# Reordered attention rounds and an earlier, re-timed preparation schedule for the expert mixture

A Trainium2 kernel in raw Bass, reviewed for correctness before it was run.

## The reference

~~~python
import numpy as np
import jax
import jax.numpy as jnp
def _softmax(x, axis=-1):
    return jax.nn.softmax(x, axis=axis)
def _gelu(x):
    return jax.nn.gelu(x, approximate=True)
def _silu(x):
    return jax.nn.silu(x)
def _sigmoid(x):
    return jax.nn.sigmoid(x)
def _layernorm(x, axis=-1, eps=1e-05):
    m = jnp.mean(x, axis=axis, keepdims=True)
    v = jnp.var(x, axis=axis, keepdims=True)
    return (x - m) / jnp.sqrt(v + eps)
def _scatter_add(tgt, idx, src, axis=0):
    return tgt.at[idx].add(src)
def _segment_sum(src, seg, n):
    return jax.ops.segment_sum(src, seg, n)
kernel_name = 'mk_hybrid_d1_jaxref_r8_65cbdb'
def setup_inputs(seed: int=0):
    np.random.seed(seed)
    _w = jnp.asarray
    def _L0_attn_a_setup():
        import jax, jax.numpy as jnp
        import numpy as np
        from math import sqrt
        HEADS = 16
        DIM_HEAD = 64
        BETA = 1.0 / sqrt(DIM_HEAD)
        key = jax.random.key(seed)
        k1, k2, k3 = jax.random.split(key, 3)
        b, n, dim = (2, 256, 128)
        inner = HEADS * DIM_HEAD
        x = jax.random.normal(k1, (b, n, dim), dtype=jnp.float32)
        W_qk = jax.random.normal(k2, (dim, 2 * inner), dtype=jnp.float32) * 0.02
        W_out = jax.random.normal(k3, (inner, dim), dtype=jnp.float32) * 0.02
        return {'x': x, 'W_qk': W_qk, 'W_out': W_out}
    _L0_attn_a_in = _L0_attn_a_setup()
    def _L0_attn_b_setup():
        import jax, jax.numpy as jnp
        import numpy as np
        D_MODEL = 128
        EXPAND = 2
        INNER = D_MODEL * EXPAND
        D_STATE = 64
        K = 3
        BSZ = 2
        SEQ = 512
        key = jax.random.key(seed)
        ks = jax.random.split(key, 12)
        s = 0.02
        def w(k, shape):
            return jax.random.normal(k, shape, jnp.float32) * s
        return {'x': jax.random.normal(ks[0], (BSZ, SEQ, D_MODEL), jnp.float32), 'W_in': w(ks[1], (D_MODEL, 2 * INNER)), 'b_in': jnp.zeros((2 * INNER,), jnp.float32), 'conv_w': w(ks[2], (INNER, K)), 'conv_b': jnp.zeros((INNER,), jnp.float32), 'W_dt': w(ks[3], (INNER, D_STATE)), 'b_dt': jnp.zeros((D_STATE,), jnp.float32), 'W_B': w(ks[4], (INNER, D_STATE)), 'b_B': jnp.zeros((D_STATE,), jnp.float32), 'W_C': w(ks[5], (INNER, D_STATE)), 'b_C': jnp.zeros((D_STATE,), jnp.float32), 'W_si': w(ks[6], (D_STATE, INNER)), 'b_si': jnp.zeros((INNER,), jnp.float32), 'D': jnp.ones((INNER,), jnp.float32), 'W_out': w(ks[7], (INNER, D_MODEL)), 'b_out': jnp.zeros((D_MODEL,), jnp.float32)}
    _L0_attn_b_in = _L0_attn_b_setup()
    def _L0_ffn_setup():
        import jax, jax.numpy as jnp
        import numpy as np
        B, S, D = (2, 256, 128)
        I = 64
        E = 16
        TOP_K = 2
        def _mlp(x, wg, wu, wd):
            return jnp.einsum('bsi,id->bsd', jax.nn.silu(x @ wg) * (x @ wu), wd)
        key = jax.random.key(seed)
        ks = jax.random.split(key, 10)
        sc_d = 1.0 / np.sqrt(D)
        sc_i = 1.0 / np.sqrt(I)
        return {'x': jax.random.normal(ks[0], (B, S, D), dtype=jnp.float32), 'gate_w': jax.random.normal(ks[1], (D, E), dtype=jnp.float32) * sc_d, 'gate_b': jnp.zeros((E,), dtype=jnp.float32), 'shared_wg': jax.random.normal(ks[2], (D, I), dtype=jnp.float32) * sc_d, 'shared_wu': jax.random.normal(ks[3], (D, I), dtype=jnp.float32) * sc_d, 'shared_wd': jax.random.normal(ks[4], (I, D), dtype=jnp.float32) * sc_i, 'experts_wg': jax.random.normal(ks[5], (E, D, I), dtype=jnp.float32) * sc_d, 'experts_wu': jax.random.normal(ks[6], (E, D, I), dtype=jnp.float32) * sc_d, 'experts_wd': jax.random.normal(ks[7], (E, I, D), dtype=jnp.float32) * sc_i}
    _L0_ffn_in = _L0_ffn_setup()
    _d = {'L0_attn_a_x': _L0_attn_a_in['x'], 'L0_attn_a_W_qk': _L0_attn_a_in['W_qk'], 'L0_attn_a_W_out': _L0_attn_a_in['W_out'], 'L0_attn_b_W_in': _L0_attn_b_in['W_in'], 'L0_attn_b_b_in': _L0_attn_b_in['b_in'], 'L0_attn_b_conv_w': _L0_attn_b_in['conv_w'], 'L0_attn_b_conv_b': _L0_attn_b_in['conv_b'], 'L0_attn_b_W_dt': _L0_attn_b_in['W_dt'], 'L0_attn_b_b_dt': _L0_attn_b_in['b_dt'], 'L0_attn_b_W_B': _L0_attn_b_in['W_B'], 'L0_attn_b_b_B': _L0_attn_b_in['b_B'], 'L0_attn_b_W_C': _L0_attn_b_in['W_C'], 'L0_attn_b_b_C': _L0_attn_b_in['b_C'], 'L0_attn_b_W_si': _L0_attn_b_in['W_si'], 'L0_attn_b_b_si': _L0_attn_b_in['b_si'], 'L0_attn_b_D': _L0_attn_b_in['D'], 'L0_attn_b_W_out': _L0_attn_b_in['W_out'], 'L0_attn_b_b_out': _L0_attn_b_in['b_out'], 'L0_ffn_gate_w': _L0_ffn_in['gate_w'], 'L0_ffn_gate_b': _L0_ffn_in['gate_b'], 'L0_ffn_shared_wg': _L0_ffn_in['shared_wg'], 'L0_ffn_shared_wu': _L0_ffn_in['shared_wu'], 'L0_ffn_shared_wd': _L0_ffn_in['shared_wd'], 'L0_ffn_experts_wg': _L0_ffn_in['experts_wg'], 'L0_ffn_experts_wu': _L0_ffn_in['experts_wu'], 'L0_ffn_experts_wd': _L0_ffn_in['experts_wd']}
    _x0 = _d['L0_attn_a_x']
    _d['L0_attn_a_x'] = jax.random.normal(jax.random.fold_in(jax.random.key(seed), 1), (2, 1024, 128), dtype=_x0.dtype)
    del _x0
    return _d
def reference(L0_attn_a_x, L0_attn_a_W_qk, L0_attn_a_W_out, L0_attn_b_W_in, L0_attn_b_b_in, L0_attn_b_conv_w, L0_attn_b_conv_b, L0_attn_b_W_dt, L0_attn_b_b_dt, L0_attn_b_W_B, L0_attn_b_b_B, L0_attn_b_W_C, L0_attn_b_b_C, L0_attn_b_W_si, L0_attn_b_b_si, L0_attn_b_D, L0_attn_b_W_out, L0_attn_b_b_out, L0_ffn_gate_w, L0_ffn_gate_b, L0_ffn_shared_wg, L0_ffn_shared_wu, L0_ffn_shared_wd, L0_ffn_experts_wg, L0_ffn_experts_wu, L0_ffn_experts_wd):
    def _L0_attn_a_ref(x, W_qk, W_out):
        import jax, jax.numpy as jnp
        import numpy as np
        from math import sqrt
        HEADS = 16
        DIM_HEAD = 64
        BETA = 1.0 / sqrt(DIM_HEAD)
        b, n, _ = x.shape
        qk = x @ W_qk
        q, k = jnp.split(qk, 2, axis=-1)
        q = q.reshape(b, n, HEADS, DIM_HEAD).transpose(0, 2, 1, 3)
        k = k.reshape(b, n, HEADS, DIM_HEAD).transpose(0, 2, 1, 3)
        scores = jnp.einsum('bhid,bhjd->bhij', q * BETA, k)
        mask_value = -jnp.finfo(scores.dtype).max
        causal_mask = jnp.triu(jnp.ones((n, n), dtype=bool), k=1)
        scores = jnp.where(causal_mask, mask_value, scores)
        attn = jax.nn.softmax(scores, axis=-1)
        out = jnp.einsum('bhij,bhjd->bhid', attn, k)
        out = out.transpose(0, 2, 1, 3).reshape(b, n, HEADS * DIM_HEAD)
        return out @ W_out
    def _L0_attn_b_ref(x, W_in, b_in, conv_w, conv_b, W_dt, b_dt, W_B, b_B, W_C, b_C, W_si, b_si, D, W_out, b_out):
        import jax, jax.numpy as jnp
        import numpy as np
        D_MODEL = 128
        EXPAND = 2
        INNER = D_MODEL * EXPAND
        D_STATE = 64
        K = 3
        BSZ = 2
        SEQ = 512
        bsz, seq_len, _ = x.shape
        inner = W_in.shape[1] // 2
        k = conv_w.shape[1]
        xz = x @ W_in + b_in
        x_main, gate = (xz[..., :inner], xz[..., inner:])
        lhs = jnp.transpose(x_main, (0, 2, 1))
        rhs = conv_w[:, None, :]
        conv = jax.lax.conv_general_dilated(lhs, rhs, window_strides=(1,), padding=[(k - 1, 0)], dimension_numbers=('NCH', 'OIH', 'NCH'), feature_group_count=inner)
        x_main = jnp.transpose(conv, (0, 2, 1)) + conv_b
        x_main = jax.nn.silu(x_main)
        dt = jax.nn.sigmoid(x_main @ W_dt + b_dt)
        Bm = x_main @ W_B + b_B
        Cm = x_main @ W_C + b_C
        def step(state, inp):
            dt_t, B_t, C_t = inp
            state = (1.0 - dt_t) * state + dt_t * B_t
            return (state, C_t * state)
        xs = (jnp.moveaxis(dt, 1, 0), jnp.moveaxis(Bm, 1, 0), jnp.moveaxis(Cm, 1, 0))
        state0 = jnp.zeros((bsz, dt.shape[-1]), x.dtype)
        _, y = jax.lax.scan(step, state0, xs)
        y = jnp.moveaxis(y, 0, 1)
        mu = jnp.mean(y, axis=-1, keepdims=True)
        var = jnp.var(y, axis=-1, keepdims=True)
        y = (y - mu) * jax.lax.rsqrt(var + 1e-05)
        y = y @ W_si + b_si
        y = y + D * x_main
        y = y * jax.nn.sigmoid(gate)
        return y @ W_out + b_out
    def _L0_ffn_ref(x, gate_w, gate_b, shared_wg, shared_wu, shared_wd, experts_wg, experts_wu, experts_wd):
        import jax, jax.numpy as jnp
        import numpy as np
        B, S, D = (2, 256, 128)
        I = 64
        E = 16
        TOP_K = 2
        def _mlp(x, wg, wu, wd):
            return jnp.einsum('bsi,id->bsd', jax.nn.silu(x @ wg) * (x @ wu), wd)
        router_logits = jax.nn.sigmoid(x @ gate_w + gate_b)
        expert_values, expert_indices = jax.lax.top_k(router_logits, k=TOP_K)
        expert_values = expert_values / jnp.sum(expert_values, axis=-1, keepdims=True)
        hg = jnp.einsum('bsd,edi->bsei', x, experts_wg)
        hu = jnp.einsum('bsd,edi->bsei', x, experts_wu)
        all_outputs = jnp.einsum('bsei,eid->bsed', jax.nn.silu(hg) * hu, experts_wd)
        selected = jnp.take_along_axis(all_outputs, expert_indices[..., None], axis=2)
        expert_weighted = jnp.sum(expert_values[..., None] * selected, axis=2)
        return x + _mlp(x, shared_wg, shared_wu, shared_wd) + expert_weighted
    x = L0_attn_a_x
    x = x + _L0_attn_a_ref(_layernorm(x, axis=-1), L0_attn_a_W_qk, L0_attn_a_W_out)
    x = x + _L0_ffn_ref(_layernorm(x, axis=-1), L0_ffn_gate_w, L0_ffn_gate_b, L0_ffn_shared_wg, L0_ffn_shared_wu, L0_ffn_shared_wd, L0_ffn_experts_wg, L0_ffn_experts_wu, L0_ffn_experts_wd)
    x = x + _L0_attn_b_ref(_layernorm(x, axis=-1), L0_attn_b_W_in, L0_attn_b_b_in, L0_attn_b_conv_w, L0_attn_b_conv_b, L0_attn_b_W_dt, L0_attn_b_b_dt, L0_attn_b_W_B, L0_attn_b_b_B, L0_attn_b_W_C, L0_attn_b_b_C, L0_attn_b_W_si, L0_attn_b_b_si, L0_attn_b_D, L0_attn_b_W_out, L0_attn_b_b_out)
    x = x + _L0_ffn_ref(_layernorm(x, axis=-1), L0_ffn_gate_w, L0_ffn_gate_b, L0_ffn_shared_wg, L0_ffn_shared_wu, L0_ffn_shared_wd, L0_ffn_experts_wg, L0_ffn_experts_wu, L0_ffn_experts_wd)
    return x
_drawn_inputs = setup_inputs
def setup_inputs(seed=0):
    import zlib
    import numpy as np
    out = dict(_drawn_inputs(seed))
    spreads = {'L0_attn_b_b_in': (0.0, 0.8),
     'L0_attn_b_conv_b': (0.0, 0.592),
     'L0_attn_b_b_dt': (0.0, 2.0),
     'L0_attn_b_b_B': (0.0, 0.996),
     'L0_attn_b_b_C': (0.0, 1.556),
     'L0_attn_b_b_si': (0.0, 0.449),
     'L0_attn_b_D': (1.0, 0.6),
     'L0_attn_b_b_out': (0.0, 0.1),
     'L0_ffn_gate_b': (0.0, 0.1)}
    factors = {'L0_attn_b_W_in': 8.0,
     'L0_attn_b_conv_w': 8.0,
     'L0_attn_b_W_dt': 30.704,
     'L0_attn_b_W_B': 8.0,
     'L0_attn_b_W_C': 8.0,
     'L0_attn_b_W_si': 2.975}
    for name, (base, spread) in spreads.items():
        noise = np.random.default_rng([zlib.crc32(name.encode()), seed]).standard_normal(out[name].shape)
        drawn = base * np.exp(spread * noise) if base else spread * noise
        out[name] = jnp.asarray(drawn.astype(out[name].dtype))
    for name, factor in factors.items():
        out[name] = (out[name] * factor).astype(out[name].dtype)
    return out
~~~

## The kernel before

This version passed the check below.

Parts that the change does not touch are left out, as marked.

~~~python
from contextlib import ExitStack
import concourse.bass as bass
from concourse import mybir
FP32 = mybir.dt.float32
F32R = mybir.dt.float32r
BF16 = mybir.dt.bfloat16
I32 = mybir.dt.int32
ALU = mybir.AluOpType
ACT = mybir.ActivationFunctionType
AX = mybir.AxisListType
P = 128
BATCH, SEQ, D = 2, 1024, 128
TOKENS = BATCH * SEQ
TILES = TOKENS // P
BANK = 512
GROUPS = TOKENS // BANK
PER = BANK // P
EPS = 1e-5
HEADS, DH = 16, 64
PAIRS = HEADS // 2
QT = SEQ // P
BETA = DH ** -0.5
MASKED = -3.0e38
EXPERTS, INTER = 16, 64
STEPS = EXPERTS // 2 + 1
INNER, STATE, TAPS = 256, 64, 3
# ... lines 27 to 31 left out
class Scope:
# ... lines 33 to 39 left out
    def sb(self, name, shape, dt=FP32):
        return self.stack.enter_context(self.nc.sbuf_tensor(f"{self.tag}_{name}", shape, dt))
    def ps(self, name, n=1):
        banks = [self.stack.enter_context(self.nc.psum_tensor(f"{self.tag}_{name}{i}", [P, BANK], FP32))
                 for i in range(n)]
        return banks if n > 1 else banks[0]
    def sem(self, name):
        return self.stack.enter_context(self.nc.semaphore(f"{self.tag}_{name}"))
# ... lines 48 to 60 left out
def layernorm_transposed(nc, s, k, load, banks, xn, sync_first, vector_first, gpsimd_work):
    EARLY = GROUPS // BATCH
# ... lines 63 to 69 left out
    inverted = s.sem("inverted")
    transposed, high, low = s.sem("transposed"), s.sem("high"), s.sem("low")
    def grp(t, n):
        return t[:, n * PER:(n + 1) * PER, :]
# ... lines 74 to 86 left out
    def low_part(dve, n):
        dve.wait_ge(high, n + 1)
        c = slice(n * BANK, (n + 1) * BANK)
        dve.tensor_tensor(k.xlo[:, c], tp[n % EARLY][:, :], k.xhi[:, c].bitcast(FP32), ALU.subtract).then_inc(low, 1)
    with nc.Block() as block:
        @block.sync
# ... lines 93 to 97 left out
            gpsimd_work(pool)
        @block.vector
        def _(dve):
            count = [0]
            def statistics(n):
                dve.wait_ge(x_loaded[n], 16)
                count[0] = row_statistics(dve, grp(stats, n), grp(moments, n), grp(k.x, n), small, count[0], varied)
            def invert(n):
                dve.wait_ge(rooted, n + 1)
                dve.reciprocal(cols(rstd, n), cols(sd, n)).then_inc(inverted, 1)
            for n in range(EARLY):
                statistics(n)
            for n in range(EARLY):
                invert(n)
                norm(dve, n)
            for n in range(EARLY, GROUPS):
                statistics(n)
            vector_first(dve)
            for n in range(EARLY):
                low_part(dve, n)
            for n in range(EARLY, GROUPS):
                invert(n)
        @block.scalar
        def _(act):
            act.wait_ge(k.ident_made, 2)
            for n in range(GROUPS):
                act.wait_ge(varied, n + 1)
                act.activation(cols(sd, n), grp(moments, n)[:, :, 1], ACT.Sqrt, bias=k.eps[:, :]).then_inc(rooted, 1)
            for n in range(EARLY):
                high_part(act, n)
        @block.tensor
        def _(pe):
            for n in range(EARLY):
                turn(pe, n)
    def later(piece):
        def issue(eng):
            for n in range(EARLY, GROUPS):
                piece(eng, n)
        return issue
    return later(norm), later(turn), later(high_part), later(low_part), low
HALF = QT // 2
UNITS = PAIRS * BATCH
SLOTS = [[(0, 0, 4)], [(1, 1, 4), (3, 3, 4)], [(2, 2, 4), (6, 6, 8)], [(0, 4, 8)], [(1, 4, 8)], [(2, 4, 8)],
         [(3, 4, 8)], [(4, 4, 8)], [(5, 5, 8), (7, 7, 8)]]
NSLOT = len(SLOTS)
MAX_FILLS = [[(0, 0, 1, 0), (1, 0, 2, P)], [(3, 0, 4, 0)], [(2, 0, 3, 0)], [(4, 0, 4, 0)], [(5, 0, 4, 0)],
             [(6, 4, 7, 0)], [(6, 0, 4, 0)], [(7, 0, 4, 0)], [(4, 4, 5, 0), (5, 4, 6, P)], [(7, 4, 8, 0)]]
NMAX = len(MAX_FILLS)
BURSTS = [[(0, 0), (1, 0), (2, 0), (1, 1)], [(3, 0), (2, 1)], [(4, 0)], [(5, 0), (6, 0)], [(7, 0), (8, 0), (8, 1)]]
NBURST = len(BURSTS)
ROUNDS = [[("S", 0)], [("S", 1), ("M", 0), ("S", 2), ("M", 1)], [("S", 3), ("M", 2), ("S", 4), ("M", 3), ("M", 4)],
          [("S", 5), ("M", 5), ("S", 6), ("M", 6), ("M", 7)], [("M", 8), ("S", 7), ("M", 9), ("S", 8)]]
FIRST_OF_HALF = {0: 0, 1: 1}
BURST_OF = [max(r for r, b in enumerate(BURSTS) if any(s == slot for s, _ in b)) for slot in range(NSLOT)]
SUM_NEEDS = [1, 0, 1, 2, 4, 2, 5, 6, 7, 8, 8]
NSUM = len(SUM_NEEDS)
HALF_SUMS = [4, NSUM]
SUMMED_AT = [1, 2, 5, 4, 4, 6, 7, 8, 10]
def ring_uses():
    uses = [("K", 0, 0), ("Q", 0, 0), ("T", 0, 0)] + [("M", 0, m) for m in range(NMAX)] + [("K", 1, 0)]
    for unit in range(UNITS):
        more = unit + 1 < UNITS
        for r, row in enumerate(ROUNDS):
            if r == 0 and more:
                uses.append(("T", unit + 1, 0))
            uses += [(what, unit if what == "S" else unit + 1, n) for what, n in row if what == "S" or more]
            if r == 0 and more:
                uses.append(("Q", unit + 1, 0))
            if r == NBURST - 1 and unit + 2 < UNITS:
                uses.append(("K", unit + 2, 0))
    return uses
def attention(nc, k, w_qk, load_x, load_w_out):
    uses = ring_uses()
    number = {use: i for i, use in enumerate(uses)}
    with Scope(nc, "at") as s:
        def two(name, dt=F32R):
            return [s.sb(f"{name}{u}", [P, SEQ], dt) for u in range(2)]
        qh, ql, kh, kl, m_rows = two("qh"), two("ql"), two("kh"), two("kl"), two("m_rows")
        probs = s.sb("probs", [P, 2, NSLOT * BANK])
        sums = k.x[:, :, :].rearrange("p t d -> p (t d)").rearrange("p (l q) -> p l q", l=2)
        k_nat = [s.sb(f"k_nat{u}", [P, QT, P]) for u in range(3)]
        k_t = k.room[:, 0:SEQ]
        w_raw = s.sb("w_raw", [P, 2, P])
        w_hi = [s.sb(f"w_hi{i}", [P, 2, P], F32R) for i in range(2)]
        w_lo = [s.sb(f"w_lo{i}", [P, 2, P], F32R) for i in range(2)]
        inv = [s.sb(f"inv{h}", [P, BANK]) for h in range(2)]
        half_max = s.sb("half_max", [P, 2, QT, 2])
        row_max = s.sb("row_max", [P, 2, DH])
        neg_pick = s.sb("neg_pick", [P, QT])
        ones_r = s.sb("ones_r", [P, P], F32R)
        ones = s.sb("ones", [P, DH])
        eye2, mask2 = s.sb("eye2", [P, 2, P], BF16), s.sb("mask2", [P, 2, P], BF16)
        after_query = s.sb("after_query", [P, BANK])
        ring = [s.stack.enter_context(nc.psum_tensor(f"at_ring{i}", [P, 2, BANK], FP32)) for i in range(3)]
        out_ps, misc = s.ps("out"), s.ps("misc")
        consts, cleared = s.sem("consts"), s.sem("cleared")
        w_loaded, w_split = s.sem("w_loaded"), s.sem("w_split")
        proj_ready, hi_done, kt_done = s.sem("proj_ready"), s.sem("hi_done"), s.sem("kt_done")
        k_low, q_low = s.sem("k_low"), s.sem("q_low")
        knat_ps_ready, knat_done = s.sem("knat_ps_ready"), s.sem("knat_done")
        max_ready, max_taken, row_max_done = s.sem("max_ready"), s.sem("max_taken"), s.sem("row_max_done")
        rows_ps_ready, rows_done = s.sem("rows_ps_ready"), s.sem("rows_done")
# ... lines 200 to 206 left out
        def pair_free(pe, what, unit, n=0):
            at = number[(what, unit, n)] - 3
            if at < 0:
                return
            before, u, m = uses[at]
            if before == "S":
                pe.wait_ge(exp_done, NSLOT * u + m + 1)
# ... lines 214 to 223 left out
        def part(slot, seg, a, b):
            at = at_slot(slot, seg) - P * SLOTS[slot][seg][1]
            return probs[:, :, at + a * P:at + b * P]
        def keys_low(eng, unit):
            eng.wait_ge(hi_done, 2 * unit + 1)
# ... lines 229 to 265 left out
        with nc.Block() as block:
# ... lines 267 to 274 left out
            def _(pool):
                def add_up(unit, n):
# ... lines 277 to 304 left out
                    elif n == 9:
                        done = more(5, 8, 8, 0)
                    else:
                        done = more(7, 8, 8, 1)
                    done.then_inc(summed, 1)
# ... lines 310 to 317 left out
            def _(act):
# ... lines 319 to 356 left out
                for unit in range(UNITS):
                    more = unit + 1 < UNITS
                    for r, row in enumerate(ROUNDS):
                        if r == 0 and more:
                            natural_keys(unit + 1)
# ... lines 362 to 374 left out
            def _(dve):
# ... lines 376 to 380 left out
                def maxima(unit, m):
                    dve.wait_ge(max_ready, 2 * (NMAX * unit + m) + 2)
                    for i, a, b, at in MAX_FILLS[m]:
                        w, out = (b - a) * P, int(a > 0)
                        if b <= i:
                            last = dve.reduce_max(half_max[:, :, i, out], pair("M", unit, m)[:, :, at:at + w], AX.X)
                            continue
                        for l in range(2):
                            sums_ps = pair("M", unit, m)[:, l, at:at + w]
                            last = dve.tensor_tensor_reduce(
                                out=sums_ps, in0=sums_ps, in1=after_query[:, BANK - w:BANK],
# ... lines 392 to 403 left out
                def scale_out(g, half):
                    dve.wait_ge(inv_done, 2 * g + half + 1)
                    dve.wait_ge(av_done, 2 * (NBURST * g + (NBURST if half else 1)))
                    at = (g // BATCH) * TOKENS + (g % BATCH) * SEQ + half * BANK
                    dve.tensor_tensor(k.attn_t[:, at:at + BANK], out_ps[:, :], inv[half][:, :], ALU.mult)\
                       .then_inc(out_used, 1)
                queries_low(0)
# ... lines 411 to 417 left out
                for unit in range(UNITS):
                    more = unit + 1 < UNITS
                    for r, row in enumerate(ROUNDS):
                        if r == 0:
                            if unit == 0:
# ... lines 423 to 442 left out
            def _(pe):
                def project(unit, what):
# ... lines 445 to 447 left out
                    for half in range(2):
                        at = (unit % BATCH) * SEQ + half * BANK
                        c, out = slice(at, at + BANK), pair(what, unit)[:, half, :]
                        pe.matmul(out, w_hi[p % 2][:, a, :], k.xhi[:, c], start=True, stop=False)
                        pe.matmul(out, w_hi[p % 2][:, a, :], k.xlo[:, c], start=False, stop=False)
# ... lines 453 to 462 left out
                def max_scores(unit, m):
                    u, out = unit % 2, pair("M", unit, m)
                    pe.wait_ge(hi_done, 2 * unit + 2)
                    pair_free(pe, "M", unit, m)
                    for i, a, b, at in MAX_FILLS[m]:
                        for l in range(2):
                            last = pe.matmul(out[:, l, at:at + (b - a) * P], qh[u][rows(l), i * P:(i + 1) * P],
                                             kh[u][rows(l), a * P:b * P], start=True, stop=True)
                            if (i, a, b, at) == MAX_FILLS[m][-1]:
                                last.then_inc(max_ready, 1)
                def turn_max(unit):
# ... lines 474 to 478 left out
                def scores(unit, slot):
# ... lines 480 to 485 left out
                    for seg, (j, a, b) in enumerate(SLOTS[slot]):
# ... lines 487 to 492 left out
                        for l in range(2):
                            pe.matmul(to[l], kl[u][rows(l), keys], qh[u][rows(l), q], start=False, stop=False)
                        for h in range(2 if a == j else 0):
                            for l in range(2):
                                pe.matmul(to[l][:, 0:P], mask2[rows(l), h, :], eye2[rows(l), h, :], start=False, stop=False)
# ... lines 498 to 501 left out
                def outputs(g, r):
# ... lines 503 to 508 left out
                    for slot, seg in BURSTS[r]:
                        j, a, b = SLOTS[slot][seg]
                        o = (a % HALF) * P
                        for l in range(2):
                            at = at_slot(slot, seg)
                            last = pe.matmul(out_ps[rows(l), o:o + (b - a) * P], k_nat[g % 3][:, j, rows(l)],
                                             probs[:, l, at:at + (b - a) * P], start=(j == 0),
                                             stop=((slot, seg) == BURSTS[r][-1] and r in (0, NBURST - 1)))
                            if (slot, seg) == BURSTS[r][-1]:
                                last.then_inc(av_done, 1)
                def denominators(g, half):
                    pe.wait_ge(summed, NSUM * g + HALF_SUMS[half])
                    if half:
                        pe.wait_ge(rows_done, min(g + 2, UNITS))
                    wait(pe, ln_done, 2 * g + half)
                    for l in range(2):
                        pe.matmul(misc[rows(l), :], ones[:, :], sums[:, l, half * BANK:(half + 1) * BANK],
                                  start=True, stop=True).then_inc(den_ready, 1)
                project(0, "K")
                project(0, "Q")
                turn_keys(0)
                pe.wait_ge(consts, 11)
                pe.wait_ge(cleared, 4)
                for m in range(NMAX):
                    if m == NMAX // 2:
                        turn_rest(pe)
                    max_scores(0, m)
                pe.wait_ge(x_low, GROUPS)
                project(1, "K")
                for unit in range(UNITS + 1):
                    more = unit + 1 < UNITS
                    for r, row in enumerate(ROUNDS):
                        if r == 0 and unit < UNITS:
                            turn_max(unit)
                        if unit:
                            outputs(unit - 1, r)
                        if r == 1 and unit:
                            denominators(unit - 1, 1)
                        if unit == UNITS:
                            continue
                        if r == 3:
                            denominators(unit, 0)
                        if r == 0 and more:
                            turn_keys(unit + 1)
                        for what, n in row:
                            if what == "S":
                                scores(unit, n)
                            elif more:
                                max_scores(unit + 1, n)
                        if r == 0 and more:
                            project(unit + 1, "Q")
                        if r == NBURST - 1 and unit + 2 < UNITS:
                            project(unit + 2, "K")
RING = 2
BUFS = 3
SPREAD = 4
LAST = STEPS - 1
NSTEPS = STEPS * GROUPS
PREPARE = dict(statistics=-21, root=-17, norm=-16, residual=-15, turn=-14, high=-13,
               low=-13, logits=-10, sigmoid=-9, natural=-8, route1=-8, route2=-7, route3=-6, turn_w=-5, w_high=-5)
FINISH = dict(add_up=0, statistics=2, root=4, norm=4, turn=6, high=7, low=7)
SOURCE_TILES = [[-23, -22.8, -22.6, -22.4], [-20, -19, -18, -17], [-13, -10, -9, -8.7], [-6.4, -6.3, -6.2, -2.5]]
SOURCE_ADDED = [-22, -12.5, -8.5, -1.3]
ORDER = ["source", "add_up", "sigmoid"] + [p for p in PREPARE if p != "sigmoid"]
def agenda(pieces, with_finish, tiles=False):
    found = []
    for n in range(GROUPS):
        for piece in pieces:
            if piece == "source":
                found += [(at, piece, n, t) for t, at in enumerate(SOURCE_TILES[n])] if tiles else \
                    [(SOURCE_ADDED[n], piece, n, 0)]
            if piece in PREPARE:
                at = PREPARE[piece] + STEPS * n
                if piece == "root" and n == 1:
                    at = PREPARE["sigmoid"]
                found.append((at, piece, n, "prepare"))
            if piece in FINISH and (with_finish or piece == "add_up"):
                found.append((FINISH[piece] + STEPS * (n + 1), piece, n, "finish"))
    return sorted(found, key=lambda f: (f[0], ORDER.index(f[1])))
class GroupNorm:
    def __init__(self, s, tag):
        self.xn = s.sb(f"{tag}_xn", [P, PER, D])
        self.stats, self.moments = s.sb(f"{tag}_stats", [P, PER, 6]), s.sb(f"{tag}_moments", [P, PER, 2])
        self.sd, self.rstd = [s.sb(f"{tag}_{n}", [P, PER]) for n in ("sd", "rstd")]
        self.small, self.varied, self.rooted, self.normed, self.turned, self.high, self.low = [
            s.sem(f"{tag}_{n}") for n in ("small", "varied", "rooted", "normed", "turned", "high", "low")]
    def statistics(self, dve, n, x):
        row_statistics(dve, self.stats, self.moments, x, self.small, 2 * n, self.varied)
    def norm(self, dve, n, x):
        dve.wait_ge(self.rooted, n + 1)
        dve.reciprocal(self.rstd[:, :], self.sd[:, :]).then_inc(self.small, 1)
        dve.wait_ge(self.small, 2 * n + 2)
        wait(dve, self.turned, n)
        scale_rows(dve, self.xn, x, self.moments, self.rstd, self.normed)
    def low_part(self, dve, n, lo, hi, bank):
        dve.wait_ge(self.high, n + 1)
        dve.tensor_tensor(lo, bank[:, :], hi.bitcast(FP32), ALU.subtract).then_inc(self.low, 1)
    def root(self, act, n, eps):
        act.wait_ge(self.varied, n + 1)
        act.activation(self.sd[:, :], self.moments[:, :, 1], ACT.Sqrt, bias=eps[:, :]).then_inc(self.rooted, 1)
    def high_part(self, act, n, hi, bank):
        act.wait_ge(self.turned, n + 1)
        act.activation(hi, bank[:, :], ACT.Copy).then_inc(self.high, 1)
    def turn(self, pe, n, bank, ident):
        pe.wait_ge(self.normed, n + 1)
        for t in range(PER):
            last = pe.transpose(bank[:, t * P:(t + 1) * P], self.xn[:, t, :], ident[:, :])
        last.then_inc(self.turned, 1)
def mixture(nc, tag, k, f, source, source_ready=None, load_x=None, weights=None, next_norm=False, store=None, ahead_of=None):
    with Scope(nc, tag) as s:
        g_ps, u_ps, acc, misc = s.ps("g", RING), s.ps("u", RING), s.ps("acc"), s.ps("misc", 2)
        src_ps = [g_ps[0], g_ps[1], u_ps[0], u_ps[1]]
        gate = [s.sb(f"gate{r}", [P, BANK]) for r in range(BUFS)]
        prod = [s.sb(f"prod{r}", [P, BANK]) for r in range(BUFS)]
        hid = [s.sb(f"hid{r}", [P, BANK]) for r in range(BUFS)]
        wb = [s.sb(f"wb{r}", [P, BANK]) for r in range(SPREAD)]
        wb_loaded = [s.sem(f"wb_loaded{r}") for r in range(SPREAD)]
        g_ready, u_ready = s.sem("g_ready"), s.sem("u_ready")
        gated, weighted = s.sem("gated"), s.sem("weighted")
        hid_ready, down_done, acc_used, stored = s.sem("hid_ready"), s.sem("down_done"), s.sem("acc_used"), s.sem("stored")
        x_loaded = [s.sem(f"x_loaded{n}") for n in range(GROUPS if load_x else 0)]
        sourced, added, summed = s.sem("sourced"), s.sem("added"), s.sem("summed")
        before, after = GroupNorm(s, "before"), GroupNorm(s, "after") if next_norm else None
        score_t = s.sb("score_t", [EXPERTS, BANK])
        full = [P, PER, EXPERTS]
# ... lines 634 to 641 left out
        wt_far = nc.dram_tensor(f"{tag}_wt_far", [2, EXPERTS, BANK], FP32)
# ... lines 643 to 664 left out
        with nc.Block() as block:
            @block.tensor
            def _(pe):
# ... lines 668 to 673 left out
                def down(g):
                    n, st = divmod(g, STEPS)
                    pe.wait_ge(hid_ready, g + 1)
                    if st == 0:
# ... lines 678 to 683 left out
                def step(g):
# ... lines 685 to 689 left out
                    if g == NSTEPS:
                        down(g - 2)
                        return down(g - 1)
                    n, st = divmod(g, STEPS)
                    r = g % RING
                    if st == 0:
                        pe.wait_ge(before.low, n + 1)
                    if g == 1:
                        pe.wait_ge(added, GROUPS)
# ... lines 699 to 702 left out
                    if g == 0:
                        emit("turn_w", 0, "first")
                        emit("logits", 1, "first")
                    if g > 1:
                        down(g - 2)
                def emit(piece, n, kind):
# ... lines 709 to 717 left out
                    elif piece == "turn":
                        if n == 0:
                            pe.wait_ge(before.low, GROUPS)
                        else:
                            pe.wait_ge(nat_read, GROUPS)
                            pe.wait_ge(after.low, n)
                        after.turn(pe, n, misc[0], k.ident)
                    elif piece == "logits" and (n != 1 or kind == "first"):
                        if n == 0 and weights:
                            pe.wait_ge(low_split, 1)
                        pe.wait_ge(before.low, n + 1)
                        wait(pe, wt_done, n)
                        o = misc[1][0:EXPERTS, :]
                        pe.matmul(o, f.gate_hi[:, :], k.xhi[:, cols(n)], start=True, stop=False)
                        pe.matmul(o, f.gate_hi[:, :], k.xlo[:, cols(n)], start=False, stop=False)
                        pe.matmul(o, f.gate_lo[:, :], k.xhi[:, cols(n)], start=False, stop=True)\
                          .then_inc(logit_ready, 1)
                    elif piece == "natural":
                        pe.wait_ge(scored, n + 1)
                        if next_norm:
                            wait(pe, after.low, n - 2)
                        for t in range(PER):
                            last = pe.transpose(misc[0][:, t * EXPERTS:(t + 1) * EXPERTS],
                                                score_t[:, t * P:(t + 1) * P], k.ident[0:EXPERTS, 0:EXPERTS])
                        last.then_inc(nat_ready, 1)
                    elif piece == "turn_w" and (n > 0 or kind == "first"):
                        pe.wait_ge(w_ready, n + 1)
                        for t in range(PER):
                            last = pe.transpose(misc[1][0:EXPERTS, t * P:(t + 1) * P], w[:, t, :], k.ident[:, :])
                        last.then_inc(wt_ready, 1)
                interleave(("source", "turn", "logits", "natural", "turn_w"), emit, step, tiles=True)
            @block.scalar
            def _(act):
# ... lines 751 to 756 left out
                def emit(piece, n, kind):
                    norm = before if kind == "prepare" else after
                    if piece == "root":
                        norm.root(act, n, k.eps)
# ... lines 761 to 764 left out
                    elif piece == "high":
# ... lines 766 to 772 left out
                        if n == 1 and norm is before:
                            act.preload_act_table_set("silu_and_others")
                    elif piece == "sigmoid":
                        act.wait_ge(logit_ready, n + 1)
                        wait(act, nat_ready, n)
                        act.activation(score_t[:, :], misc[1][0:EXPERTS, :], ACT.Sigmoid, bias=f.gate_b[:, :])\
                           .then_inc(scored, 1)
                    elif piece == "w_high":
                        act.wait_ge(wt_ready, n + 1)
                        wait(act, wt_stored, 16 * n)
                        act.activation(f.wt[:, :], misc[1][0:EXPERTS, :], ACT.Copy).then_inc(wt_done, 1)
                interleave(("root", "high", "sigmoid", "w_high"), emit, step)
            @block.vector
            def _(dve):
# ... lines 787 to 791 left out
                def step(g):
                    if g is None or g == NSTEPS:
                        return
                    n, st = divmod(g, STEPS)
                    r = g % BUFS
                    if st < LAST:
                        dve.wait_ge(weighted, LAST * n + st + 1)
                    else:
                        dve.wait_ge(gated, g + 1)
                    dve.wait_ge(u_ready, g + 1)
                    wait(dve, down_done, g - BUFS + 1)
                    left = prod[r] if st < LAST else gate[r]
                    dve.tensor_tensor(hid[r][:, :], left[:, :], u_ps[g % RING][:, :], ALU.mult).then_inc(hid_ready, 1)
                def emit(piece, n, kind):
                    norm = before if kind == "prepare" else after
                    if piece == "source":
                        dve.wait_ge(sourced, n + 1)
# ... lines 809 to 813 left out
                    elif piece == "statistics":
                        if norm is before:
                            dve.wait_ge(added, n + 1)
                        else:
                            dve.wait_ge(acc_used, n + 1)
                        norm.statistics(dve, n, grp(k.x, n))
                    elif piece == "norm":
# ... lines 821 to 823 left out
                        if ahead_of and n == 1 and norm is after:
                            ahead_of.split_low(dve)
                    elif piece == "low":
                        norm.low_part(dve, n, k.xlo[:, cols(n)], k.xhi[:, cols(n)], misc[0])
                        if weights and n == 0 and norm is before:
                            for i, (lo, hi, src) in enumerate(((f.gate_lo[:, :], f.gate_hi[:, :], gate_raw[:, :]),
# ... lines 830 to 832 left out
                                dve.tensor_tensor(lo, src, hi.bitcast(FP32), ALU.subtract).then_inc(low_split, 1)
                    elif piece == "route1":
                        if weights and n == 0:
                            dve.wait_ge(iota_made, 1)
# ... lines 837 to 847 left out
                        then(last)
                    elif piece == "route2":
                        dve.tensor_copy(at_f[:, :, :], at_top[:, :, 0:2].rearrange("p t r -> p r t"))
                        then(dve.reciprocal(rec[:, :], den[:, :]))
                        dve.tensor_tensor(share[:, :, :], top[:, :, 0:2].rearrange("p t r -> p r t"),
                                          rec[:, :].unsqueeze(1).to_broadcast([P, 2, PER]), ALU.mult)
                        then(dve.tensor_tensor(picked[:, :, :, :], f.iota[:, :, :].unsqueeze(1).to_broadcast([P, 2, PER, EXPERTS]),
                                               at_f[:, :, :].unsqueeze(3).to_broadcast([P, 2, PER, EXPERTS]), ALU.is_equal))
                    elif piece == "route3":
                        then(dve.tensor_tensor(parts[:, :, :, :], picked[:, :, :, :],
                                               share[:, :, :].unsqueeze(3).to_broadcast([P, 2, PER, EXPERTS]), ALU.mult))
                        wait(dve, wt_ready, n)
                        dve.tensor_tensor(w[:, :, :], parts[:, 0, :, :], parts[:, 1, :, :], ALU.add).then_inc(w_ready, 1)
                    elif piece == "add_up":
                        dve.wait_ge(down_done, STEPS * (n + 1))
                        dve.wait_ge(summed, n + 1)
                        dve.tensor_tensor(grp(k.x, n), grp(k.xr, n),
                                          acc[:, :].rearrange("p (t d) -> p t d", t=PER), ALU.add).then_inc(acc_used, 1)
                interleave(("source", "statistics", "norm", "low", "route1", "route2", "route3", "add_up"),
                           emit, step)
            @block.gpsimd
            def _(pool):
# ... lines 870 to 877 left out
                def step(g):
                    if g is None or g == NSTEPS:
                        return
                    n, st = divmod(g, STEPS)
                    if st < LAST:
                        pool.wait_ge(gated, g + 1)
# ... lines 884 to 893 left out
            if True:
                @block.sync
                def _(sp):
# ... lines 897 to 918 left out
                    for n in range(GROUPS + 1):
# ... lines 920 to 925 left out
                        if n and store is not None:
                            sp.wait_ge(acc_used, n)
                            sp.dma_start(grp(store, n - 1), grp(k.x, n - 1)).then_inc(stored, 16)
                        for st in range(SPREAD, LAST if n < GROUPS else 0):
                            spread(n, st)
                    if store is not None:
                        sp.wait_ge(stored, 16 * GROUPS)
class StateSpaceWeights:
    def __init__(self, s, ins):
        KT = INNER // P
# ... lines 936 to 975 left out
def state_space(nc, k, v, z):
    KT = INNER // P
    PAD = TAPS - 1
    SETS = BATCH * KT
    MAIN = 2 * SETS
    GATE_BANKS = 5
    with Scope(nc, "ss") as s:
# ... lines 983 to 1012 left out
        def bank(i):
            return i if i < MAIN else 8 - GATE_BANKS + (i - MAIN) % GATE_BANKS
        def tokens(b, h):
            return slice(b * SEQ + h * BANK, b * SEQ + (h + 1) * BANK)
# ... lines 1017 to 1020 left out
        with nc.Block() as block:
# ... lines 1022 to 1046 left out
            def _(pe):
                def project_in(i):
                    m, b, h = fill(i)
                    if i >= MAIN:
                        pe.wait_ge(in_used, bank(i) + 1 if i < MAIN + GATE_BANKS else i - GATE_BANKS + 1)
                    o, c, r = ps[bank(i)][:, :], slice(m * P, (m + 1) * P), tokens(b, h)
                    pe.matmul(o, v.w_in_hi[:, c], k.xhi[:, r], start=True, stop=False)
# ... lines 1054 to 1064 left out
                def turn_y(h):
                    pe.wait_ge(y_done, h + 1)
                    for t in range(PER):
                        at = (h * PER + t) * P
                        last = pe.transpose(ps[6 + h][:, t * P:(t + 1) * P], y[:, at:at + P], k.ident[:, :])
                    last.then_inc(nat_ready, 1)
                def turn_back(h):
# ... lines 1072 to 1101 left out
            def _(act):
                def use(i):
                    m, b, h = fill(i)
                    act.wait_ge(in_ready, i + 1)
                    dst = xm[m][:, b, PAD + h * BANK:PAD + (h + 1) * BANK] if m < KT else sg[m - KT][:, tokens(b, h)]
                    act.activation(dst, ps[bank(i)][:, :], ACT.Identity if m < KT else ACT.Sigmoid,
                                   bias=b_in[:, m:m + 1]).then_inc(in_used, 1)
                def silu(h):
# ... lines 1110 to 1139 left out
            def _(dve):
# ... lines 1141 to 1145 left out
                def convolve(h):
                    for i in range(SETS):
                        b, c = divmod(i, KT)
                        dve.wait_ge(in_used, SETS * h + i + 1)
                        if h:
                            dve.wait_ge(tapped, i + 1)
                        o, at = cv[h][:, i, :], h * BANK
                        if h == 0:
                            then(dve.tensor_scalar(o, xm[c][:, b, at:at + BANK], conv_w[:, c, 0:1], None, ALU.mult))
                        then(dve.scalar_tensor_tensor(out=o, in0=xm[c][:, b, at + 1:at + 1 + BANK],
                                                      scalar=conv_w[:, c, 1:2], in1=o, op0=ALU.mult, op1=ALU.add))
                        dve.scalar_tensor_tensor(out=o, in0=xm[c][:, b, at + 2:at + 2 + BANK],
                                                 scalar=conv_w[:, c, 2:3], in1=o, op0=ALU.mult, op1=ALU.add)\
                           .then_inc(conv_done, 1)
                def scan(h):
# ... lines 1161 to 1164 left out
                    then(dve.scalar_tensor_tensor(out=drive[:, r], in0=ps[3 * h + 1][:, :], scalar=b_s["B"][:, :],
                                                  in1=dt_t[:, r], op0=ALU.add, op1=ALU.mult))
                    first = 0.0 if h == 0 else state[:, BANK - 1:BANK]
                    then(dve.tensor_tensor_scan(state[:, r], decay[:, r], drive[:, r], first, ALU.mult, ALU.add))
                    dve.wait_ge(ssm_ready, 3 * h + 3)
                    dve.scalar_tensor_tensor(out=y[:, r], in0=ps[3 * h + 2][:, :], scalar=b_s["C"][:, :],
                                             in1=state[:, r], op0=ALU.add, op1=ALU.mult).then_inc(y_done, 1)
                def natural(h):
                    return ps[6 + h][:, :].rearrange("p (t s) -> p t s", s=STATE)
                def statistics(h):
                    dve.wait_ge(nat_ready, h + 1)
                    count[0] = row_statistics(dve, stats[:, h, :, :], moments[:, h, :, :], natural(h), link, count[0], varied)
                def norm(h):
                    dve.wait_ge(rooted, h + 1)
                    then(dve.reciprocal(rstd[:, h, :], sd[:, h, :]))
                    scale_rows(dve, y_c[:, h, :, :], natural(h), moments[:, h, :, :], rstd[:, h, :], normed)
                def close(h, i):
                    b, c = divmod(i, KT)
# ... lines 1183 to 1242 left out
def rest(nc, k, r, ins, pick, load_x, w_out_loaded, out_view):
    KT = INNER // P
# ... lines 1245 to 1248 left out
    f.wu_hi, f.wu_lo = r.sb("wu_hi", shape, F32R), r.sb("wu_lo", shape, F32R)
    f.wd = r.sb("wd", [P, STEPS, D])
    f.gate_hi, f.gate_lo = r.sb("gate_hi", [P, EXPERTS], F32R), r.sb("gate_lo", [P, EXPERTS], F32R)
    f.gate_b = r.sb("gate_b", [EXPERTS, 1])
# ... lines 1253 to 1273 left out
def kernel(**inputs):
# ... lines 1275 to 1279 left out
    for name, a in inputs.items():
        a = np.ascontiguousarray(a)
        arrays[f"in_{name}"] = a
        ins[name[len("L0_"):]] = nc.dram_tensor(f"in_{name}", a.shape, mybir.dt.from_np(a.dtype),
                                                kind="ExternalInput").ap()
    out = nc.dram_tensor("out", (BATCH, SEQ, D), FP32, kind="ExternalOutput").ap()
# ... lines 1286 to 1289 left out
~~~

## The change

The change retunes two software pipelines without touching any arithmetic. In attention, score tiles and next-unit maxima tiles are interleaved differently within rounds 2, 3 and 4, so that the three PSUM pairs of the ring turn over more evenly. In the mixture, preparation of token groups 2 and 3 (norm, transpose, logits, routing) moves one or two steps earlier. The transpose of the routing weights (`turn_w`) moves later for group 1 and their copy (`w_high`) for groups 0 and 1, so ScalarE and TensorE stall less on the routing chain.

~~~diff
--- before.py
+++ after.py
@@ -144,10 +144,10 @@
              [(6, 4, 7, 0)], [(6, 0, 4, 0)], [(7, 0, 4, 0)], [(4, 4, 5, 0), (5, 4, 6, P)], [(7, 4, 8, 0)]]
 NMAX = len(MAX_FILLS)
 BURSTS = [[(0, 0), (1, 0), (2, 0), (1, 1)], [(3, 0), (2, 1)], [(4, 0)], [(5, 0), (6, 0)], [(7, 0), (8, 0), (8, 1)]]
 NBURST = len(BURSTS)
-ROUNDS = [[("S", 0)], [("S", 1), ("M", 0), ("S", 2), ("M", 1)], [("S", 3), ("M", 2), ("S", 4), ("M", 3), ("M", 4)],
-          [("S", 5), ("M", 5), ("S", 6), ("M", 6), ("M", 7)], [("M", 8), ("S", 7), ("M", 9), ("S", 8)]]
+ROUNDS = [[("S", 0)], [("S", 1), ("M", 0), ("S", 2), ("M", 1)], [("M", 2), ("S", 3), ("S", 4), ("M", 3), ("M", 4)],
+          [("M", 5), ("S", 5), ("S", 6), ("M", 6), ("M", 7)], [("S", 7), ("M", 8), ("S", 8), ("M", 9)]]
 FIRST_OF_HALF = {0: 0, 1: 1}
 BURST_OF = [max(r for r, b in enumerate(BURSTS) if any(s == slot for s, _ in b)) for slot in range(NSLOT)]
 SUM_NEEDS = [1, 0, 1, 2, 4, 2, 5, 6, 7, 8, 8]
 NSUM = len(SUM_NEEDS)
@@ -564,9 +564,11 @@
 SPREAD = 4
 LAST = STEPS - 1
 NSTEPS = STEPS * GROUPS
 PREPARE = dict(statistics=-21, root=-17, norm=-16, residual=-15, turn=-14, high=-13,
-               low=-13, logits=-10, sigmoid=-9, natural=-8, route1=-8, route2=-7, route3=-6, turn_w=-5, w_high=-5)
+               low=-13, logits=-10, sigmoid=-9, natural=-8, route1=-8, route2=-7, route3=-6, turn_w=-3, w_high=-3)
+SOONER = dict.fromkeys(PREPARE, 2) | dict(natural=1, route1=1)
+SHORT = dict(turn_w=1, w_high=1)
 FINISH = dict(add_up=0, statistics=2, root=4, norm=4, turn=6, high=7, low=7)
 SOURCE_TILES = [[-23, -22.8, -22.6, -22.4], [-20, -19, -18, -17], [-13, -10, -9, -8.7], [-6.4, -6.3, -6.2, -2.5]]
 SOURCE_ADDED = [-22, -12.5, -8.5, -1.3]
 ORDER = ["source", "add_up", "sigmoid"] + [p for p in PREPARE if p != "sigmoid"]
@@ -577,9 +579,9 @@
             if piece == "source":
                 found += [(at, piece, n, t) for t, at in enumerate(SOURCE_TILES[n])] if tiles else \
                     [(SOURCE_ADDED[n], piece, n, 0)]
             if piece in PREPARE:
-                at = PREPARE[piece] + STEPS * n
+                at = PREPARE[piece] + STEPS * n - (SOONER[piece] if n > 1 else n * SHORT.get(piece, 0))
                 if piece == "root" and n == 1:
                     at = PREPARE["sigmoid"]
                 found.append((at, piece, n, "prepare"))
             if piece in FINISH and (with_finish or piece == "add_up"):
~~~

## The check

The check is the build for the chip, then a run in the instruction-level simulator with its race detector on. The run must end, and the outputs must be finite and agree with the reference within bounds. The ways it can end:

A. it passes
B. a data race: two accesses to the same memory (SBUF, PSUM or DRAM) that nothing orders, a PSUM bank conflict among them
C. a semaphore race: a wait that different increments can meet, or an increment or clear that is not ordered with a wait and can change what the wait sees
D. deadlock or hang: instructions wait on each other for ever, whether the build finds the cycle, the simulator stops, or the run times out
E. NaN or inf turns up in an output or on the way
F. wrong values: finite, but they differ from the reference by more than the check allows
G. a read of memory that was never written or still holds another tile's data, or an access out of bounds
H. the build refuses the kernel: no space, an operand or instruction that the hardware rules do not allow, or a check of the builder such as low-precision accumulation
I. the chip stops the program with an error

## The review, before the run

**Attention ring.** `ring_uses` and the TensorE loop both derive their order from `ROUNDS`, and `pair_free` looks up the use three places earlier, so pair numbers and waits follow the new order. Within a unit the S order is still 0..8 and the M order 0..9, so the counts in `exp_done` and `max_ready` keep their meaning.

The new sequence is S1 M0 S2 M1 M2 S3 S4 M3 M4 M5 S5 S6 M6 M7 S7 M8 S8 M9 K, then T S0 Q.
- Predecessors three back: M2←M0, S3←S2, S4←M1, M3←M2, M4←S3, M5←S4, S5←M3, S6←M4.
- M6←M5, M7←S5, S7←S6, M8←M6, S8←M7, M9←S7, K←M8, T←S8, S0←M9.
- Each predecessor is consumed by ScalarE or VectorE in an order that does not need the later use.

No S or M crosses a round boundary, so these still hold:
- `BURST_OF` against `outputs`;
- `HALF_SUMS[0]` = 4, which needs only slots 1 and 2 from round 1;
- the `denominators` placement.

M9 now comes last, but `turn_max` of that unit is still issued after it. Any mid-round work in the omitted VectorE or ScalarE lines is the residual risk.

**Mixture times (STEPS = 9).**

| n | stat | root | norm | resid | turn | high/low | logits | sigmoid | natural | route1/2/3 | turn_w |
|---|---|---|---|---|---|---|---|---|---|---|---|
| 1 | -12 | -9 | -7 | -6 | -5 | -4 | step 0 | 0 | 1 | 1/2/3 | 5 |
| 2 | -5 | -1 | 0 | 1 | 2 | 3 | 6 | 7 | 9 | 9/9/10 | 13 |
| 3 | 4 | 8 | 9 | 10 | 11 | 12 | 15 | 16 | 18 | 18/18/19 | 22 |

**misc[0].** The order is turn0, natural0, turn1, natural1, turn2, natural2, turn3, after-turn0 (15), natural3 (18), after-turn1 (24). This is the old order. `wait(pe, after.low, n - 2)` for natural3 needs after-low0 at 16, which comes earlier.

**misc[1].** The order is logits0, turn_w0, logits1, turn_w1 (5), logits2 (6), turn_w2 (13), logits3 (15), turn_w3 (22). This is also unchanged. logits2 waits `wt_done` 2, which is `w_high` at 5. logits3 waits 3, which is 13.

**ScalarE start.** `w_high`(0) at -3 waits `wt_ready` from TensorE's step 0. high1 at -4 now precedes it and needs only turn1 at -5. root2 at -1 follows. VectorE's norm2 at 0 needs that root and nothing from its own step 0. No cycle.

**Forward dependency.** `add_up`(0) at 9 waits `down_done` 9, which TensorE issues in step 10. Before that TensorE has natural2 at 9, needing sigmoid2 at 7, and steps 9 and 10, needing hid 8. None of these needs VectorE work after `add_up`. norm3, route1 and route2 share time 9 and sort after it. At 18, natural3 needs sigmoid3 (16) and after-low0 (16). Safe.

**Least trusted place.** stat2 (-5) now precedes low1 (-4). Formerly low1's wait on `high` fenced norm1 before `moments` was rewritten.
- `small` still alternates: norm1 makes 4, stat2 makes 5.
- The stats tile is free because norm1 waited `rooted` 2, after the aggregation finished.
- `moments` appears to be rewritten only after a wait on stat2's own `small` increment. `row_statistics` is not shown, but it is handed the semaphore and base count `2 * n`. That increment comes from an instruction queued behind `scale_rows`, so norm1's reads are over.
- root2's write of `sd` waits `varied` 3, which is later than norm1's reciprocal.

**Other buffers.**
- `xn`: norm2 waits `turned` 2 and `summed` 2, and residual1 at -6 is earlier.
- `w`: route3 waits `wt_ready` n.
- `score_t`: sigmoid waits `nat_ready` n.
- `f.wt`: `w_high` waits `wt_stored` 16n.
- route1 to route2 back to back: `then(last)` fences it.
- Source banks: step 1 still waits `added` for all four groups.

**Numerics and build.** Same operations, shapes and tiles. An extra Sqrt near the Silu preload costs at most a table load.

Chances: A 82%, B 5%, C 2%, D 7%, E 1%, F 1%, G 1%, H 1%, I 0%.

Forecast: A

## The result

The version passed the check. It also gave the right result on a Trainium2 chip.

## An earlier try

An earlier version of this change deadlocked:

~~~text
DeadlockException: Deadlock detected!
simulate(): machine quiescent with 42 timeline(s) still parked — deadlock:
  core 0 I-6942: parked on DeviceAcquire { device: Engine { engine: PE, component: WAIT_STAGE }, role: OTHER, parts: DeviceParts { mask: 65535, mode: 0 } }
  core 0 I-6942: parked on SemWait { wait: SyncWait { sync_type: semaphore, id: 181, ant_name: Some("m1_wt_done"), wait_mode: sem_ge_imm, wait_value: Some(2), wait_reg: None }, receive_overhead_ns: 29 }
  core 0 I-6943: parked on DeviceAcquire { device: Engine { engine: PE, component: WAIT_STAGE }, role: OTHER, parts: DeviceParts { mask: 65535, mode: 0 } }
  core 0 I-6944: parked on DeviceAcquire { device: Engine { engine: PE, component: WAIT_STAGE }, role: OTHER, parts: DeviceParts { mask: 65535, mode: 0 } }
  core 0 I-6946: parked on DeviceAcquire { device: Engine { engine: PE, component: WAIT_STAGE }, role: OTHER, parts: DeviceParts { mask: 65535, mode: 0 } }
  core 0 I-6947: parked on DeviceAcquire { device: Engine { engine: PE, component: WAIT_STAGE }, role: OTHER, parts: DeviceParts { mask: 65535, mode: 0 } }
[cut]
~~~

From that version to this one:

~~~diff
--- before.py
+++ after.py
@@ -561,31 +561,32 @@
                             project(unit + 2, "K")
 RING = 2
 BUFS = 3
 SPREAD = 4
 LAST = STEPS - 1
 NSTEPS = STEPS * GROUPS
 PREPARE = dict(statistics=-21, root=-17, norm=-16, residual=-15, turn=-14, high=-13,
                low=-13, logits=-10, sigmoid=-9, natural=-8, route1=-8, route2=-7, route3=-6, turn_w=-3, w_high=-3)
 SOONER = dict.fromkeys(PREPARE, 2) | dict(natural=1, route1=1)
+SHORT = dict(turn_w=1, w_high=1)
 FINISH = dict(add_up=0, statistics=2, root=4, norm=4, turn=6, high=7, low=7)
 SOURCE_TILES = [[-23, -22.8, -22.6, -22.4], [-20, -19, -18, -17], [-13, -10, -9, -8.7], [-6.4, -6.3, -6.2, -2.5]]
 SOURCE_ADDED = [-22, -12.5, -8.5, -1.3]
 ORDER = ["source", "add_up", "sigmoid"] + [p for p in PREPARE if p != "sigmoid"]
 def agenda(pieces, with_finish, tiles=False):
     found = []
     for n in range(GROUPS):
         for piece in pieces:
             if piece == "source":
                 found += [(at, piece, n, t) for t, at in enumerate(SOURCE_TILES[n])] if tiles else \
                     [(SOURCE_ADDED[n], piece, n, 0)]
             if piece in PREPARE:
-                at = PREPARE[piece] + STEPS * n - (SOONER[piece] if n > 1 else 0)
+                at = PREPARE[piece] + STEPS * n - (SOONER[piece] if n > 1 else n * SHORT.get(piece, 0))
                 if piece == "root" and n == 1:
                     at = PREPARE["sigmoid"]
                 found.append((at, piece, n, "prepare"))
             if piece in FINISH and (with_finish or piece == "add_up"):
                 found.append((FINISH[piece] + STEPS * (n + 1), piece, n, "finish"))
     return sorted(found, key=lambda f: (f[0], ORDER.index(f[1])))
 class GroupNorm:
     def __init__(self, s, tag):
         self.xn = s.sb(f"{tag}_xn", [P, PER, D])
~~~

## Which parts matter

Each of these was run through the same check:

- the change without its part at lines 148 to 149 (from `ROUNDS = [[("S", 0)], [("S", 1), ("M", 0), ("S", 2), ("M", 1)], [("S",`) of the kernel before: passed the check
- the change without its part at lines 581 to 581 (from `at = PREPARE[piece] + STEPS * n`) of the kernel before: passed the check

## Why

**Routing weights on `misc[1]`.** This is the place an earlier try decides. `logits` of group n writes `misc[1]` and first issues `wait(pe, wt_done, n)`. That count comes from `w_high` of group n-1 on ScalarE, which waits `wt_ready`. `turn_w` of group n-1 on TensorE supplies `wt_ready`. So in TensorE's own order `turn_w`(n-1) must stand before `logits`(n).

In this version `turn_w`(1) is at -3 + 9 - 1 = 5 and `logits`(2) at -10 + 18 - 2 = 6. `turn_w`(2) is at 13 and `logits`(3) at 15. On TensorE `turn_w`(0) needs no time from the table, because step 0 emits `turn_w` and then `logits`(1) by hand.

The earlier try lacked `SHORT`, so `turn_w`(1) was at 6, the same time as `logits`(2). The sort key is `(f[0], ORDER.index(f[1]))`, and `logits` stands before `turn_w` in `ORDER`. On TensorE the waiter `logits`(2) therefore came first and `turn_w`(1) stood behind it. `logits`(2) waited for ScalarE's `w_high`(1), which waited for the `turn_w`(1) that could not issue. The message fits: TensorE's wait stage is held by a wait on `m1_wt_done` for the value 2.

With line 581 put back, `logits`(2) is at 8 and `turn_w`(1) at 6, and that run passed. So the later `turn_w=-3` does no harm alone. The tie came from combining it with the two-step advance of groups 2 and 3 only. The one step from `SHORT` removes it.

**Natural scores and transposes on `misc[0]`.** `natural`(1) is at 1 and `turn`(2) at 2, one step apart. They were at 1 and 4 before. One more step for `turn` in `SOONER` would tie them, and `turn` sorts before `natural`. The two uses of the bank would then change places. Not run.

`natural`(3) at 18 waits `after.low` 1. That comes from the finish pieces at 15 and 16, which are earlier on their engines.

**Statistics of group 2.** `statistics`(2) at -5 now comes before `low`(1) at -4 on VectorE, after `norm`(1) at -7. `stats` and `moments` are single buffers, and `small` is one semaphore. The check, with its race detector on, found no unordered access there. Which line of `row_statistics` orders the rewrite of `moments` after the reads of `norm`(1) is not visible, since that body is left out.

**The attention ring.** `ring_uses` builds its list from `ROUNDS`, the TensorE loop walks the same rows, and `pair_free` looks up `number[(what, unit, n)] - 3`. A permutation inside a row therefore moves the ring slots and their waits together. S still runs 0 to 8 and M 0 to 9, so counts such as `NSLOT * u + m + 1` keep their meaning.

No score tile changes row. So `denominators(unit, 0)`, issued at the start of round 3, still has slot 2 before it. `HALF_SUMS` asks for four sums, and these need slots up to 2. Moving `("S", 2)` into round 3 would put that score behind the wait that depends on it. Not run. The change without its `ROUNDS` part also passed, so the mixture part does not rely on the new rounds.

**Not settled.** The new line 581 with the old `turn_w=-5, w_high=-5` was not run. `SHORT` on `turn_w` alone was not run. Nothing shown gives the time saved by either part.

## On a chip

A simulator pass alone leaves open how the engines really overlap. The check counts a PSUM bank conflict among its races; the Trainium skill's page "PSUM — Partial Sum Buffer" says that two engines in one bank and quadrant at once are reported by the chip as an error, without arbitrating. Here the version also gave the right result on a Trainium2 chip. Nothing is shown for the speed.

## The review in hindsight

The forecast was right. The step that decided it was the listing for `misc[1]`: "logits0, turn_w0, logits1, turn_w1 (5), logits2 (6)", with "logits2 waits `wt_done` 2, which is `w_high` at 5". That is exactly the order whose reversal hung the earlier try. The ring table in the attention part is also correct, use by use.

Two points fall short. The least trust went to `statistics`(2) and `moments`, where the check found nothing wrong; the order that hung the earlier try holds by a single step, between 5 and 6. The review did not say that a tie would sort `logits` first, although `ORDER` and the sort key show it. It also speaks of "An extra Sqrt near the Silu preload". The number of Sqrt calls is unchanged: `root`(2) moves from 1 to -1, and both times lie after the preload in `high`(1) at -4.

## What to carry to other kernels

When a schedule table is retimed for only some groups, compute the times at the seam between shifted and unshifted groups, and sort ties by the real key. On an engine that issues in order, a piece that waits on a count must come after the piece on the same engine that leads to that count, even when the chain passes through another engine. Where slot numbers and waits are derived from the same list as the issue order, a reorder within a row carries them along. Still check that each kind of tile keeps its own order where semaphore counts assume it, that no use waits for one issued later, and that consumers fixed to row boundaries still find their tiles.
